# A change to a kernel

A Trainium2 kernel in raw Bass. Each change is traced through the code before it is run; then its result is given, and at the end why.

## The inputs

From the reference program:

~~~python
kernel_name = 'mk_seq_preln_d1_jaxref_r4_7a21b0'
_drawn_inputs = setup_inputs
def setup_inputs(seed: int=0):
    np.random.seed(seed)
    _w = jnp.asarray
    def _L0_attn_setup():
        import jax, jax.numpy as jnp
        import numpy as np
        N_EMBD = 256
        N_HEAD = 16
        HEAD = N_EMBD // N_HEAD
        key = jax.random.key(seed)
        ks = jax.random.split(key, 6)
        B, S = (4, 512)
        scale = 1.0 / np.sqrt(N_EMBD)
        return {'x': jax.random.normal(ks[0], (B, S, N_EMBD), dtype=jnp.float32), 'Wq': jax.random.normal(ks[1], (N_EMBD, N_EMBD), dtype=jnp.float32) * scale, 'Wk': jax.random.normal(ks[2], (N_EMBD, N_EMBD), dtype=jnp.float32) * scale, 'Wv': jax.random.normal(ks[3], (N_EMBD, N_EMBD), dtype=jnp.float32) * scale, 'Wo': jax.random.normal(ks[4], (N_EMBD, N_EMBD), dtype=jnp.float32) * scale, 'bo': jnp.zeros((N_EMBD,), dtype=jnp.float32)}
    _L0_attn_in = _L0_attn_setup()
    def _L0_ffn_setup():
        import jax, jax.numpy as jnp
        import numpy as np
        INT8_MAX = 127.0
        def _absmax_scale(x, axes):
            amax = jnp.max(jnp.abs(x), axis=axes, keepdims=True)
            return jnp.maximum(amax, 1e-12) / INT8_MAX
        key = jax.random.key(seed)
        k1, k2 = jax.random.split(key)
        lhs = jax.random.normal(k1, (4, 2048, 256), dtype=jnp.float32)
        rhs = jax.random.normal(k2, (256, 256), dtype=jnp.float32)
        return {'lhs': lhs, 'rhs': rhs}
    _L0_ffn_in = _L0_ffn_setup()
    _d = {'L0_attn_x': _L0_attn_in['x'], 'L0_attn_Wq': _L0_attn_in['Wq'], 'L0_attn_Wk': _L0_attn_in['Wk'], 'L0_attn_Wv': _L0_attn_in['Wv'], 'L0_attn_Wo': _L0_attn_in['Wo'], 'L0_attn_bo': _L0_attn_in['bo'], 'L0_ffn_rhs': _L0_ffn_in['rhs']}
    _x0 = _d['L0_attn_x']
    _d['L0_attn_x'] = jax.random.normal(jax.random.fold_in(jax.random.key(seed), 1), (4, 2048, 256), dtype=_x0.dtype)
    del _x0
    return _d
def setup_inputs(seed=0):
    import zlib
    import numpy as np
    out = dict(_drawn_inputs(seed))
    spreads = {'L0_attn_bo': (0.0, 0.1)}
    factors = {}
    for name, (base, spread) in spreads.items():
        noise = np.random.default_rng([zlib.crc32(name.encode()), seed]).standard_normal(out[name].shape)
        drawn = base * np.exp(spread * noise) if base else spread * noise
        out[name] = jnp.asarray(drawn.astype(out[name].dtype))
    for name, factor in factors.items():
        out[name] = (out[name] * factor).astype(out[name].dtype)
    return out
~~~

## The kernel

This version passes the check below. Parts that the changes do not touch are left out, as marked.

~~~python
import concourse.bass as bass
from concourse import mybir
from contextlib import ExitStack
F32 = mybir.dt.float32
BF16 = mybir.dt.bfloat16
ALU = mybir.AluOpType
ACT = mybir.ActivationFunctionType
AX = mybir.AxisListType
B, S, D = 4, 2048, 256
H, DH = 16, 16
P = 128
TOK = B * S
CH = 512
NCH = S // CH
TPC = CH // P
KC = D // P
G = 4
NG = H // G
ITS = B * NG
NT = S // P
PARTS = 3
TERMS = [(0, 0), (0, 1), (1, 0), (1, 1), (0, 2), (2, 0)]
ROWS = DH * len(TERMS)
STACK = ROWS + PARTS
NEG = -3.0e38
EPS = 1e-5
MAGIC = 12582912.0
SCALE = float(DH) ** -0.5
def chunk_pairs():
    return [(a, k) for k in reversed(range(NCH)) for a in reversed(range(k, NCH))]
MAX_ITEMS = [(h, a * TPC + t, k) for a, k in chunk_pairs() for t in range(TPC) for h in range(G)]
STEPS = [(c, kb) for c in reversed(range(NCH)) for kb in range(TPC * (c + 1))]
NMAX = len(MAX_ITEMS) + 2
NSTEP = len(STEPS)
LAG = 2
PRING = 4
def step_cols(c, kb):
    return max(0, kb - TPC * c) * P
def over_batches(eng, body):
    with eng.Fori(0, B - 1) as b:
        body(b, False)
    body(B - 1, True)
def hold(eng, sem, value, passed):
    eng.wait_ge(sem, value)
    eng.sem_inc(passed, 1)
def build(nc, x, Wq, Wk, Wv, Wo, bo, Wf, out):
    x_t = x.rearrange("b s d -> (b s) d")
    out_t = out.rearrange("b s d -> (b s) d")
    def dram(name, shape, dt):
        return nc.dram_tensor(name, shape, dt, kind="Internal").ap()
    qk_d = [dram("q_parts", (PARTS, B * D, S), BF16), dram("k_parts", (PARTS, B * D, S), BF16)]
    v_d = dram("v_ones", (ITS, P, NT, G * 32), F32)
    u_d = dram("unnormalised", (ITS * G, 32, S), F32)
    r_d = dram("inverse_sums", (ITS * G, S), F32)
    with ExitStack() as ctx:
        passed = {e: ctx.enter_context(nc.semaphore(f"passed_{e}")) for e in ("sp", "pool", "dve")}
        PS = ctx.enter_context(nc.psum_tensor("psum", [P, 8, 512], F32))
        identf = ctx.enter_context(nc.sbuf_tensor("identf", [P, P], F32))
        identb = ctx.enter_context(nc.sbuf_tensor("identb", [P, P], BF16))
        mask = ctx.enter_context(nc.sbuf_tensor("mask", [P, CH], F32))
        eps = ctx.enter_context(nc.sbuf_tensor("eps", [P, 1], F32))
        constants(nc, passed, identf, identb, mask, eps)
        project(nc, passed, x_t, Wq, Wk, Wv, qk_d, v_d, PS, identf, eps)
        attend(nc, passed, qk_d, v_d, u_d, r_d, PS, identb, mask)
        finish(nc, passed, x_t, Wo, bo, Wf, u_d, r_d, out_t, PS, identf, identb, eps)
def constants(nc, passed, identf, identb, mask, eps):
    with ExitStack() as ctx:
        set_ = ctx.enter_context(nc.semaphore("c_set"))
        done = ctx.enter_context(nc.semaphore("c_done"))
        block = ctx.enter_context(nc.Block())
        @block.gpsimd
        def _(pool):
            nc.gpsimd.memset(identf[:], 0.0).then_inc(set_, 1)
            nc.gpsimd.memset(identb[:], 0.0).then_inc(set_, 1)
            nc.gpsimd.memset(mask[:], 0.0).then_inc(set_, 1)
            nc.gpsimd.memset(eps[:], EPS).then_inc(done, 1)
            hold(pool, set_, 3, passed["pool"])
            for m in (identf, identb):
                nc.gpsimd.affine_select(out=m[:], in_=m[:], compare_op=ALU.not_equal, fill=1.0, base=0,
                                        pattern=[[-1, P]], channel_multiplier=1).then_inc(done, 1)
            nc.gpsimd.affine_select(out=mask[:, CH - P:], in_=mask[:, CH - P:], compare_op=ALU.is_ge, fill=NEG,
                                    base=0, pattern=[[-1, P]], channel_multiplier=1).then_inc(done, 1)
            hold(pool, done, 4, passed["pool"])
def project(nc, passed, x_t, Wq, Wk, Wv, qk_d, v_d, PS, identf, eps):
    ctx = ExitStack()
    with ctx:
        def sb(name, shape, dt=F32):
            return ctx.enter_context(nc.sbuf_tensor(name, shape, dt))
        def sem(name):
            return ctx.enter_context(nc.semaphore(name))
# ... lines 91 to 97 left out
        rstd = [sb(f"rstd{s}", [P, TPC]) for s in range(2)]
        part = [[sb(f"part{s}{i}", [P, 2, KC, CH], BF16) for i in range(PARTS)] for s in range(2)]
        rest = [sb(f"rest{s}", [P, 2, KC, CH]) for s in range(2)]
        vst = [sb(f"vst{s}", [P, TPC, H, 32]) for s in range(2)]
# ... lines 102 to 119 left out
        STORES = 2 * PARTS + NG
        block = ctx.enter_context(nc.Block())
        def ahead(b, c, k):
            return b + (c + k) // NCH, (c + k) % NCH
        @block.sync
        def _(sp):
            def load(b, c):
                sp.dma_start(xs[c % 2][:], x_t[bass.ds((b * NCH + c) * CH, CH), :]
                             .rearrange("(t p) d -> p t d", p=P)).then_inc(x_in[c % 2], 16)
            for s in range(2):
                sp.sem_inc(stored[s], 16)
            hold(sp, ones_set, 2, passed["sp"])
            load(0, 0)
            for t, src in zip(w, (Wq, Wk, Wv)):
                sp.dma_start(t[:], src.rearrange("(k p) n -> p k n", p=P)).then_inc(w_in, 16)
            load(0, 1)
            def batch(b, last):
                for c in range(NCH):
                    n, s = b * NCH + c, c % 2
                    if not (last and c + 2 >= NCH):
                        hold(sp, xn_ready, n + 1, passed["sp"])
                        load(*ahead(b, c, 2))
                    hold(sp, lo_ready, n * 2 + 2, passed["sp"])
                    for i in range(2):
                        for p in range(PARTS):
                            sp.dma_start(qk_d[i][p, bass.ds(b * D, D), c * CH:(c + 1) * CH]
                                         .rearrange("(o r) t -> r o t", r=P),
                                         part[s][p][:, i]).then_inc(stored[s], 16)
                    hold(sp, v_staged, n + 2, passed["sp"])
                    for g in range(NG):
                        sp.dma_start(v_d[bass.ds(b * NG + g, 1), :, c * TPC:(c + 1) * TPC, :]
                                     .rearrange("o p k d -> (o p) k d"),
                                     vst[s][:, :, g * G:(g + 1) * G, :].rearrange("p t h d -> p t (h d)")
                                     ).then_inc(stored[s], 16)
            over_batches(sp, batch)
            for s in range(2):
                hold(sp, stored[s], 16 + B * NCH // 2 * 16 * STORES, passed["sp"])
        @block.vector
        def _(dve):
            def layernorm(b, c):
                n, s = b * NCH + c, c % 2
                dve.wait_ge(tposed, n + 1)
                dve.wait_ge(x_in[s], (b * 2 + c // 2 + 1) * 16)
                for t in range(TPC):
                    i = nc.vector.bn_stats(stats[s][:, t, :], xs[s][:, t, :])
                i.then_inc(stats_done, 1)
                hold(dve, stats_done, n + 1, passed["dve"])
                for t in range(TPC):
                    i = nc.vector.bn_aggr(mv[s][:, t, :], stats[s][:, t, :])
                i.then_inc(var_ready, 1)
                dve.wait_ge(std_ready, n + 1)
                nc.vector.reciprocal(rstd[s][:], std[s][:]).then_inc(rstd_ready, 1)
                dve.wait_ge(rstd_ready, n + 1)
                for t in range(TPC):
                    i = nc.vector.tensor_scalar(xn[s][:, t, :], xs[s][:, t, :], mv[s][:, t, 0:1],
                                                rstd[s][:, t:t + 1], ALU.subtract, ALU.mult)
                i.then_inc(xn_ready, 1)
            def split(b, c):
                n, s = b * NCH + c, c % 2
                dve.wait_ge(stored[s], (b * 2 + c // 2) * (16 * STORES) + 16)
                for i in range(2):
                    dve.wait_ge(hi_ready, n * 2 + i + 1)
                    nc.vector.tensor_tensor(rest[s][:, i], PS[:, 2 + 2 * i:4 + 2 * i, :], part[s][0][:, i],
                                            ALU.subtract).then_inc(rest_ready, 1)
                for i in range(2):
                    dve.wait_ge(mid_ready, n * 2 + i + 1)
                    nc.vector.tensor_tensor(part[s][2][:, i], rest[s][:, i], part[s][1][:, i],
                                            ALU.subtract).then_inc(lo_ready, 1)
            for s in range(2):
                nc.vector.memset(vst[s][:, :, :, DH:32], 1.0).then_inc(ones_set, 1)
            dve.sem_inc(rest_ready, 2)
            layernorm(0, 0)
            def batch(b, last):
                for c in range(NCH):
                    if not (last and c + 1 >= NCH):
                        layernorm(*ahead(b, c, 1))
                    split(b, c)
            over_batches(dve, batch)
        @block.scalar
        def _(act):
            def root(b, c):
                n, s = b * NCH + c, c % 2
                act.wait_ge(var_ready, n + 1)
                nc.scalar.activation(std[s][:], mv[s][:, :, 1], ACT.Sqrt, bias=eps[:, 0:1]).then_inc(std_ready, 1)
            def take_xT(b, c):
                n, s = b * NCH + c, c % 2
                act.wait_ge(v_ready, n)
                act.wait_ge(tposed, n + 3)
                nc.scalar.copy(xnT[s][:], PS[:, 0:2, :]).then_inc(xT_ready, 1)
            act.sem_inc(v_staged, 1)
            root(0, 0)
            act.wait_ge(tposed, 3)
            nc.scalar.copy(xnT[0][:], PS[:, 0:2, :]).then_inc(xT_ready, 1)
            def batch(b, last):
                for c in range(NCH):
                    n, s = b * NCH + c, c % 2
                    more = not (last and c + 1 >= NCH)
                    if more:
                        root(*ahead(b, c, 1))
                    act.wait_ge(stored[s], (b * 2 + c // 2) * (16 * STORES) + 16)
                    for i in range(2):
                        act.wait_ge(qk_ready, n * 2 + i + 1)
                        nc.scalar.copy(part[s][0][:, i], PS[:, 2 + 2 * i:4 + 2 * i, :]).then_inc(hi_ready, 1)
                    if more:
                        take_xT(*ahead(b, c, 1))
                    for i in range(2):
                        act.wait_ge(rest_ready, n * 2 + i + 3)
                        nc.scalar.copy(part[s][1][:, i], rest[s][:, i]).then_inc(mid_ready, 1)
                    act.wait_ge(v_ready, n + 2)
                    nc.scalar.copy(vst[s][:, :, :, 0:DH],
                                   PS[:, 6:8, :].rearrange("p b (t h d) -> p (b t) h d", h=H, d=DH)
                                   ).then_inc(v_staged, 1)
            over_batches(act, batch)
        @block.tensor
        def _(pe):
            def transpose(b, c):
                n, s = b * NCH + c, c % 2
                pe.wait_ge(xn_ready, n + 1)
                for f in range(KC):
                    for t in range(TPC):
                        i = nc.tensor.transpose(PS[:, f, t * P:(t + 1) * P], xn[s][:, t, f * P:(f + 1) * P],
                                                identf[:])
                i.then_inc(tposed, 1)
            pe.sem_inc(tposed, 2)
            pe.sem_inc(v_ready, 1)
            transpose(0, 0)
            pe.wait_ge(w_in, 48)
            def batch(b, last):
                for c in range(NCH):
                    n, s = b * NCH + c, c % 2
                    pe.wait_ge(xT_ready, n + 1)
                    for i in range(2):
                        pe.wait_ge(rest_ready, n * 2 + i + 1)
                        for o in range(KC):
                            for k in range(KC):
                                m = nc.tensor.matmul(PS[:, 2 + 2 * i + o, :], w[i][:, k, o * P:(o + 1) * P],
                                                     xnT[s][:, k, :], start=k == 0, stop=k == KC - 1)
                        m.then_inc(qk_ready, 1)
                    if not (last and c + 1 >= NCH):
                        transpose(*ahead(b, c, 1))
                    pe.wait_ge(v_staged, n + 1)
                    for t in range(TPC):
                        for k in range(KC):
                            m = nc.tensor.matmul(PS[:, 6 + t // 2, (t % 2) * D:(t % 2 + 1) * D],
                                                 xnT[s][:, k, t * P:(t + 1) * P], w[2][:, k, :],
                                                 start=k == 0, stop=k == KC - 1)
                    m.then_inc(v_ready, 1)
            over_batches(pe, batch)
def attend(nc, passed, qk_d, v_d, u_d, r_d, PS, identb, mask):
    ctx = ExitStack()
    SN = G * S // P
    with ctx:
        def sb(name, shape, dt=F32):
            return ctx.enter_context(nc.sbuf_tensor(name, shape, dt))
        def sem(name):
            return ctx.enter_context(nc.semaphore(name))
        Q = [sb(f"Q{p}", [STACK, G, S], BF16) for p in range(2)]
        K = [sb(f"K{p}", [STACK, G, S], BF16) for p in range(2)]
        V = [sb(f"V{p}", [P, NT, G * 32]) for p in range(2)]
        prob = [sb(f"prob{s}", [P, G, CH]) for s in range(PRING)]
        ust = [sb(f"ust{s}", [P, CH]) for s in range(2)]
        junk = [sb(f"junk{s}", [P, CH], BF16) for s in range(3)]
        pmax = sb("pmax", [P, G, NT, NCH])
        negm = sb("negm", [P, 2, 2 * NT])
        negr = sb("negr", [P, 2, 2 * NT])
        mparts = sb("mparts", [P, 2, PARTS, 2 * NT], BF16)
        sums = sb("sums", [P, SN])
        inv = sb("inv", [P, SN])
        mT = sb("mT", [PARTS * 2 * NT, 2, P], BF16)
        chunk_in = [[sem(f"chunk_in{p}{c}") for c in range(NCH)] for p in range(2)]
        init = sem("init")
        mrows_in = sem("mrows_in")
        sums_in = sem("sums_in")
        inv_ready = sem("inv_ready")
        r_stored = sem("r_stored")
        s_ready = sem("s_ready")
        exp_done = sem("exp_done")
        masked = sem("masked")
        p_free = sem("p_free")
        u_ready = sem("u_ready")
        u_staged = sem("u_staged")
        u_stored = [sem(f"u_stored{s}") for s in range(2)]
        mx_ready = sem("mx_ready")
        mx_free = sem("mx_free")
        comb = sem("comb")
        mp_ready = sem("mp_ready")
        mT_ready = sem("mT_ready")
        LOADS = 2 * len(TERMS) + 1
        COMB = 4
        MROWS = 16 * 2 * PARTS
        block = ctx.enter_context(nc.Block())
        RING = 3
        SB, UB, MB = 0, RING, RING + 2
        NS = NSTEP * G
        def score_slot(p, i):
            return ((1 - p) * NS + i) % RING
        def last_user(p, i):
            n = (1 - p) * NS + i
            back = next(b for b in range(1, 2 * RING) if (n - b) % (2 * NS) % RING == score_slot(p, i))
            return i - back
        def iterations(eng, body, pairs=ITS // 2 - 1):
            body(0, 0)
            with eng.Fori(0, pairs) as j:
                body(j, 1)
                body(j + 1, 0)
            for it in range(2 * pairs + 1, ITS):
                body(it // 2, it % 2)
        def exists(j, p, k):
            return not isinstance(j, int) or 0 <= 2 * j + p + k < ITS
        def before(j, p):
            return (j, 0) if p == 1 else (j - 1, 1)
        def after(j, p):
            return (j, 1) if p == 0 else (j + 1, 0)
        @block.sync
        def _(sp):
            def load(j, p, c):
                it = j * 2 + p
                cols = slice(c * CH, (c + 1) * CH)
                for st, i in ((Q[p], 0), (K[p], 1)):
                    for t, term in enumerate(TERMS):
                        sp.dma_start(st[t * DH:(t + 1) * DH, :, cols],
                                     qk_d[i][term[i], bass.ds(it * (G * DH), G * DH), cols]
                                     .rearrange("(h d) t -> d h t", d=DH)).then_inc(chunk_in[p][c], 16)
                sp.dma_start(V[p][:, c * TPC:(c + 1) * TPC, :],
                             v_d[bass.ds(it, 1), :, c * TPC:(c + 1) * TPC, :]
                             .rearrange("o p k d -> (o p) k d")).then_inc(chunk_in[p][c], 16)
            def max_rows(j, p):
                it = j * 2 + p
                hold(sp, mT_ready, it + 1, passed["sp"])
                for a in range(2):
                    for i in range(PARTS):
                        sp.dma_start(Q[p][ROWS + i:ROWS + i + 1, 2 * a:2 * a + 2, :]
                                     .rearrange("p h (q n) -> p (h q) n", n=P),
                                     mT[i * 2 * NT:(i + 1) * 2 * NT, a, :]).then_inc(mrows_in, 16)
            def sums_to(it):
                hold(sp, r_stored, it * 16 + 16, passed["sp"])
                sp.dma_start(sums[:], u_d[bass.ds(it * G, G), DH, :].rearrange("h (a n) -> h a n", n=SN)
                             ).then_inc(sums_in, 16)
            def inverses_from(it):
                hold(sp, inv_ready, it + 1, passed["sp"])
                sp.dma_start(r_d[bass.ds(it * G, G), :].rearrange("h (a n) -> (h a) n", n=SN),
                             inv[:]).then_inc(r_stored, 16)
            sp.sem_inc(r_stored, 16)
            for s in range(2):
                sp.sem_inc(u_stored[s], 16)
            for p in range(2):
                for c in reversed(range(NCH)):
                    load(0, p, c)
            max_rows(0, 0)
            def body(j, p):
                it = j * 2 + p
                for ci, c in enumerate(reversed(range(NCH))):
                    hold(sp, u_staged, it * NCH + ci + 3, passed["sp"])
                    sp.dma_start(u_d[bass.ds(it * G, G), :, c * CH:(c + 1) * CH].rearrange("h r t -> (h r) t"),
                                 ust[ci % 2][:]).then_inc(u_stored[ci % 2], 16)
                    if exists(j, p, 2):
                        load(j + 1, p, c)
                    if ci == 0 and exists(j, p, -1):
                        for s in range(2):
                            hold(sp, u_stored[s], it * 32 + 16, passed["sp"])
                        sums_to(it - 1)
                    if ci == 1:
                        if exists(j, p, -1):
                            inverses_from(it - 1)
                        if exists(j, p, 1):
                            max_rows(*after(j, p))
            iterations(sp, body, ITS // 2 - 2)
            for s in range(2):
                hold(sp, u_stored[s], 16 + ITS * NCH // 2 * 16, passed["sp"])
            sums_to(ITS - 1)
            inverses_from(ITS - 1)
            hold(sp, r_stored, ITS * 16 + 16, passed["sp"])
        @block.tensor
        def _(pe):
            def max_tile(j, p, k):
                it = j * 2 + p
                pe.wait_ge(mx_free, it * NMAX + k + 1)
                bank = PS[:, MB + k % RING, :]
                if k >= len(MAX_ITEMS):
                    a = k - len(MAX_ITEMS)
                    if a == 0:
                        pe.wait_ge(mp_ready, it + 1)
                    nc.tensor.transpose(bank.bitcast(BF16)[0:PARTS * 2 * NT, 0:P],
                                        mparts[:, a].rearrange("p x q -> p (x q)"), identb[:]
                                        ).then_inc(mx_ready, 1)
                    return
                h, qt, kc = MAX_ITEMS[k]
                if k % (G * TPC) == 0:
                    for c in {qt // TPC, kc}:
                        pe.wait_ge(chunk_in[p][c], (j + 1) * (16 * LOADS))
                n = CH if kc < qt // TPC else (qt % TPC + 1) * P
                nc.tensor.matmul(bank[:, 0:n], Q[p][0:ROWS, h, qt * P:(qt + 1) * P],
                                 K[p][0:ROWS, h, kc * CH:kc * CH + n], start=True, stop=True
                                 ).then_inc(mx_ready, 1)
            def values(j, p, k):
                it = j * 2 + p
                c, kb = STEPS[k]
                lo = step_cols(c, kb)
                ci = NCH - 1 - c
                if kb == 0:
                    pe.wait_ge(u_staged, it * NCH + ci + 1)
                pe.wait_ge(exp_done, it * NS + (k + 1) * G + RING)
                if kb >= TPC * c:
                    pe.wait_ge(masked, it * NT + ci * TPC + kb - TPC * c + 1)
                last = kb == TPC * (c + 1) - 1
                for h in range(G):
                    m = nc.tensor.matmul(PS[32 * h:32 * h + 32, UB + ci % 2, lo:CH], V[p][:, kb, 32 * h:32 * h + 32],
                                         prob[k % PRING][:, h, 0:CH - lo], start=kb == 0, stop=last,
                                         skip_group_check=True)
                m.then_inc(p_free, 1)
            spread = 35
            cols = [CH - step_cols(*s) for s in STEPS]
            cost = [70 + (CH if k < q // TPC else (q % TPC + 1) * P) for h, q, k in MAX_ITEMS]
            upto = [sum(sum(cost[:n + 1]) * sum(cols[:spread]) <= sum(cost) * sum(cols[:k + 1])
                        for n in range(len(cost))) for k in range(NSTEP)]
            def body(j, p):
                it = j * 2 + p
                nj, np_ = after(j, p)
                more = exists(j, p, 1)
                pe.wait_ge(mrows_in, it * MROWS + MROWS)
                if not more:
                    for c in range(NCH):
                        pe.wait_ge(chunk_in[p][c], (j + 1) * (16 * LOADS))
                done = 0
                for k, (c, kb) in enumerate(STEPS):
                    todo = list(range(done, upto[k])) if more else []
                    done = upto[k]
                    if more and k == spread + 1:
                        todo += range(len(MAX_ITEMS), NMAX)
                    lo = step_cols(c, kb)
                    for h in range(G):
                        i = k * G + h
                        pe.wait_ge(exp_done, it * NS + last_user(p, i) + 1 + RING)
                        nc.tensor.matmul(PS[:, SB + score_slot(p, i), 0:CH - lo], K[p][:, h, kb * P:(kb + 1) * P],
                                         Q[p][:, h, c * CH + lo:(c + 1) * CH], start=True, stop=True
                                         ).then_inc(s_ready, 1)
                        if todo:
                            max_tile(nj, np_, todo.pop(0))
                        if h == 1:
                            if k >= LAG:
                                values(j, p, k - LAG)
                            elif exists(j, p, -1):
                                values(*before(j, p), NSTEP + k - LAG)
                    for i in todo:
                        max_tile(nj, np_, i)
                if not more:
                    for k in range(NSTEP - LAG, NSTEP):
                        values(j, p, k)
            pe.sem_inc(p_free, PRING)
            pe.wait_ge(init, 3)
            for k in range(NMAX):
                max_tile(0, 0, k)
            iterations(pe, body)
        @block.scalar
        def _(act):
            act.sem_inc(exp_done, RING)
            act.sem_inc(u_staged, 2)
            ends = [k for k, (c, kb) in enumerate(STEPS) if kb == TPC * (c + 1) - 1]
            def take(j, p, ci):
                it = j * 2 + p
                act.wait_ge(p_free, it * NSTEP + PRING + ends[ci] + 1)
                act.wait_ge(u_stored[ci % 2], it * 32 + ci // 2 * 16 + 16)
                nc.scalar.copy(ust[ci % 2][:], PS[:, UB + ci % 2, :]).then_inc(u_staged, 1)
            def body(j, p):
                it = j * 2 + p
                for k, (c, kb) in enumerate(STEPS):
                    n = CH - step_cols(c, kb)
                    act.wait_ge(p_free, it * NSTEP + k + 1)
                    for h in range(G):
                        i = k * G + h
                        act.wait_ge(s_ready, it * NS + i + 1)
                        nc.scalar.activation(prob[k % PRING][:, h, 0:n], PS[:, SB + score_slot(p, i), 0:n],
                                             ACT.Exp, scale=SCALE).then_inc(exp_done, 1)
                    if k - LAG in ends:
                        take(j, p, ends.index(k - LAG))
                    if k == LAG - 1 and exists(j, p, -1):
                        take(*before(j, p), NCH - 1)
                if not exists(j, p, 1):
                    take(j, p, NCH - 1)
            iterations(act, body)
        @block.gpsimd
        def _(pool):
            for p in range(2):
                nc.gpsimd.memset(K[p][ROWS:STACK, :, :], 1.0).then_inc(init, 1)
            def body(j, p):
                it = j * 2 + p
                for k, (c, kb) in enumerate(STEPS):
                    if kb < TPC * c:
                        continue
                    hold(pool, exp_done, it * NS + (k + 1) * G + RING, passed["pool"])
                    d = prob[k % PRING][:, :, 0:P]
                    nc.gpsimd.affine_select(out=d, in_=d, compare_op=ALU.is_ge, fill=0.0, base=0,
                                            pattern=[[0, G], [1, P]], channel_multiplier=-1).then_inc(masked, 1)
            iterations(pool, body)
        @block.vector
        def _(dve):
            def invert(it):
                dve.wait_ge(sums_in, it * 16 + 16)
                dve.wait_ge(r_stored, it * 16 + 16)
                nc.vector.reciprocal(inv[:], sums[:]).then_inc(inv_ready, 1)
            def maxima(j, p, sums_of=None):
                it = j * 2 + p
                n_diag = 0
                for k, (h, qt, kc) in enumerate(MAX_ITEMS):
                    if sums_of is not None and k == len(MAX_ITEMS) * 5 // 8:
                        invert(sums_of)
                    if kc < qt // TPC:
                        dve.wait_ge(mx_ready, it * NMAX + k + 1)
                    else:
                        hold(dve, mx_ready, it * NMAX + k + 1, passed["dve"])
                    bank = PS[:, MB + k % RING, :]
                    o = pmax[:, h, qt, kc:kc + 1]
                    if kc < qt // TPC:
                        nc.vector.tensor_reduce(o, bank, axis=AX.X, op=ALU.max).then_inc(mx_free, 1)
                    else:
                        n = (qt % TPC + 1) * P
                        nc.vector.tensor_tensor_reduce(out=junk[n_diag % 3][:, 0:n], in0=bank[:, 0:n],
                                                       in1=mask[:, CH - n:CH], scale=1.0, scalar=NEG, op0=ALU.add,
                                                       op1=ALU.max, accum_out=o).then_inc(mx_free, 1)
                        n_diag += 1
                dve.wait_ge(mx_free, it * NMAX + len(MAX_ITEMS) + RING)
                neg = negm[:].rearrange("p a q -> p (a q)")
                nc.vector.tensor_reduce(neg, pmax[:].rearrange("p h q c -> p (h q) c"), axis=AX.X, op=ALU.max,
                                        negate=True).then_inc(comb, 1)
                dve.wait_ge(comb, it * COMB + 1)
                nc.vector.tensor_copy(mparts[:, :, 0, :], negm[:]).then_inc(comb, 1)
                dve.wait_ge(comb, it * COMB + 2)
                nc.vector.tensor_tensor(negr[:], negm[:], mparts[:, :, 0, :], ALU.subtract).then_inc(comb, 1)
                dve.wait_ge(comb, it * COMB + 3)
                nc.vector.tensor_copy(mparts[:, :, 1, :], negr[:]).then_inc(comb, 1)
                dve.wait_ge(comb, it * COMB + 4)
                nc.vector.tensor_tensor(mparts[:, :, 2, :], negr[:], mparts[:, :, 1, :],
                                        ALU.subtract).then_inc(mp_ready, 1)
                if exists(j, p, -1):
                    dve.wait_ge(mrows_in, it * MROWS)
                for a in range(2):
                    k = len(MAX_ITEMS) + a
                    dve.wait_ge(mx_ready, it * NMAX + k + 1)
                    i = nc.vector.tensor_copy(mT[:, a, :],
                                              PS[:, MB + k % RING, :].bitcast(BF16)[0:PARTS * 2 * NT, 0:P])
                    i.then_inc(mx_free, 1)
                dve.wait_ge(mx_free, it * NMAX + NMAX + RING)
                dve.sem_inc(mT_ready, 1)
            dve.sem_inc(mx_free, RING)
            nc.vector.memset(pmax[:], NEG).then_inc(init, 1)
            dve.wait_ge(init, 3)
            maxima(0, 0)
            def body(j, p):
                prev = j * 2 + p - 1 if exists(j, p, -1) else None
                if exists(j, p, 1):
                    maxima(*after(j, p), sums_of=prev)
                else:
                    invert(prev)
            iterations(dve, body)
            invert(ITS - 1)
def finish(nc, passed, x_t, Wo, bo, Wf, u_d, r_d, out_t, PS, identf, identb, eps):
    ctx = ExitStack()
    with ctx:
        def sb(name, shape, dt=F32):
            return ctx.enter_context(nc.sbuf_tensor("f_" + name, shape, dt))
        def sem(name):
            return ctx.enter_context(nc.semaphore("f_" + name))
        wo = sb("wo", [P, KC, D])
        wf = sb("wf", [P, KC, D])
        wfT = sb("wfT", [P, KC, D])
        wqT = sb("wqT", [P, KC, D], BF16)
        wq = sb("wq", [P, KC, D], BF16)
        wamax = sb("wamax", [P, KC])
        wscale = sb("wscale", [P, KC])
        winv = sb("winv", [P, KC])
        wsb = sb("wsb", [P, KC, P])
        wsc = sb("wsc", [P, D])
        bo_in = sb("bo_in", [1, D])
        bo_rest = sb("bo_rest", [1, D])
        bo_row = sb("bo_row", [1, PARTS, 2, D], BF16)
        bo3 = sb("bo3", [PARTS, 2 * D], BF16)
        ones3 = sb("ones3", [PARTS, P], BF16)
        xs = [sb(f"x{s}", [P, TPC, D]) for s in range(4)]
        us = [sb(f"us{s}", [P, KC, CH]) for s in range(4)]
        rs = [sb(f"rs{s}", [P, KC, CH]) for s in range(4)]
        oT = [sb(f"oT{s}", [P, KC, CH]) for s in range(2)]
        x1 = [sb(f"x1{s}", [P, TPC, D]) for s in range(4)]
        hn = [sb(f"hn{s}", [P, TPC, D]) for s in range(2)]
        hq = [sb(f"hq{s}", [P, TPC, D]) for s in range(2)]
        hr = [sb(f"hr{s}", [P, TPC, D]) for s in range(2)]
        hi = [sb(f"hi{s}", [P, TPC, D], BF16) for s in range(2)]
        hT = [sb(f"hT{s}", [P, KC, CH], BF16) for s in range(2)]
# ... lines 607 to 639 left out
        LOADS = 1 + 2 * KC
        YB, TB, ZB = 0, 4, 6
        block = ctx.enter_context(nc.Block())
        def steps(eng, step, peeled=1):
            for c in range(NCH):
                step(-1, c)
            with eng.Fori(0, B - peeled) as b:
                for c in range(NCH):
                    step(b, c)
            for b in range(B - peeled, B):
                for c in range(NCH):
                    step(b, c)
        def ahead(b, c, k, do):
            b2, c2 = b + (c + k) // NCH, (c + k) % NCH
            if not isinstance(b2, int) or 0 <= b2 < B:
                do(b2, c2)
        @block.sync
        def _(sp):
            def load(b, c):
                n, s = b * NCH + c, c % 4
                hold(sp, x1_ready, n + 1, passed["sp"])
                hold(sp, y_ready, n + 1, passed["sp"])
                for o in range(KC):
                    heads = bass.ds(b * H + o * (P // DH), P // DH)
                    sp.dma_start(us[s][:, o, :], u_d[heads, 0:DH, c * CH:(c + 1) * CH]).then_inc(x_in[s], 16)
                    src = r_d[heads, c * CH:(c + 1) * CH].unsqueeze(1).to_broadcast([P // DH, DH, CH])
                    sp.dma_start(rs[s][:, o, :], src).then_inc(x_in[s], 16)
                sp.dma_start(xs[s][:], x_t[bass.ds(n * CH, CH), :]
                             .rearrange("(t p) d -> p t d", p=P)).then_inc(x_in[s], 16)
            def store(b, c):
                n, s = b * NCH + c, c % 2
                hold(sp, yo_ready, n + 5, passed["sp"])
                sp.dma_start(out_t[bass.ds(n * CH, CH), :].rearrange("(t p) d -> p t d", p=P),
                             yo[s][:]).then_inc(out_done[s], 16)
            sp.dma_start(wf[:], Wf.rearrange("(k p) n -> p k n", p=P)).then_inc(w_in, 16)
            sp.dma_start(bo_in[:], bo.rearrange("(o n) -> o n", o=1)).then_inc(w_in, 16)
            for s in range(2):
                sp.sem_inc(out_done[s], 16)
            load(0, 0)
            sp.dma_start(wo[:], Wo.rearrange("(k p) n -> p k n", p=P)).then_inc(w_in, 16)
            load(0, 1)
            hold(sp, bo_parts, 8, passed["sp"])
            sp.dma_start(bo3[:], bo_row[:].rearrange("o p h n -> o p (h n)")).then_inc(bo3_in, 16)
            def step(b, c):
                ahead(b, c, 0, store)
                ahead(b, c, 6, load)
            steps(sp, step, peeled=2)
            for s in range(2):
                hold(sp, out_done[s], 16 + B * NCH // 2 * 16, passed["sp"])
        @block.gpsimd
        def _(pool):
            def divide(b, c):
                n = b * NCH + c
                hold(pool, x_in[c % 4], (b + 1) * (16 * LOADS), passed["pool"])
                hold(pool, y_ready, n + 1, passed["pool"])
                nc.gpsimd.tensor_tensor(oT[c % 2][:], us[c % 4][:], rs[c % 4][:], ALU.mult).then_inc(oT_ready, 1)
            def residual(b, c):
                n, s = b * NCH + c, c % 2
                hold(pool, tmp_ready, n + 2, passed["pool"])
                hold(pool, out_done[s], (b * 2 + c // 2) * 16 + 16, passed["pool"])
                nc.gpsimd.tensor_tensor(yo[s][:], tmp[s][:], x1[c % 4][:], ALU.add).then_inc(yo_ready, 1)
            pool.sem_inc(oT_ready, 2)
            pool.sem_inc(yo_ready, 4)
            def step(b, c):
                ahead(b, c, 4, divide)
                ahead(b, c, 0, residual)
            steps(pool, step)
        @block.tensor
        def _(pe):
            def out_proj_half(b, c, second=False):
                n, s = b * NCH + c, c % 2
                if not second:
                    pe.wait_ge(x1_ready, n + 3)
                bank = PS[:, YB + 2 * s + second, :]
                nc.tensor.matmul(bank, ones3[:], bo3[:], start=True, stop=False,
                                 skip_group_check=True)
                if not second:
                    pe.wait_ge(oT_ready, n + 3)
                for t in range(2):
                    for k in range(KC):
                        m = nc.tensor.matmul(bank[:, t * D:(t + 1) * D],
                                             oT[s][:, k, (2 * second + t) * P:(2 * second + t + 1) * P], wo[:, k, :],
                                             start=False, stop=k == KC - 1, skip_group_check=True)
                if second:
                    m.then_inc(y_ready, 1)
            def transpose(b, c):
                n, s = b * NCH + c, c % 2
                pe.wait_ge(hi_ready, n + 1)
                pe.wait_ge(hT_ready, n + 1)
                for f in range(KC):
                    for t in range(TPC):
                        i = nc.tensor.transpose(
                            PS[:, TB, :].bitcast(BF16)[:, (f * TPC + t) * P:(f * TPC + t + 1) * P],
                            hi[s][:, t, f * P:(f + 1) * P], identb[:])
                i.then_inc(hT_ps, 1)
            def ffn(b, c):
                n, s = b * NCH + c, c % 2
                pe.wait_ge(hT_ready, n + 2)
                pe.wait_ge(tmp_ready, n + 1)
                for t in range(TPC):
                    for k in range(KC):
                        m = nc.tensor.matmul(PS[:, ZB + t // 2, (t % 2) * D:(t % 2 + 1) * D],
                                             hT[s][:, k, t * P:(t + 1) * P], wq[:, k, :],
                                             start=k == 0, stop=k == KC - 1)
                m.then_inc(z_ready, 1)
            pe.sem_inc(y_ready, 2)
            pe.wait_ge(w_in, 48)
            for o in range(KC):
                for k in range(KC):
                    i = nc.tensor.transpose(PS[:, TB + 1, o * D + k * P:o * D + (k + 1) * P],
                                            wf[:, k, o * P:(o + 1) * P], identf[:])
            i.then_inc(wpe, 1)
            pe.wait_ge(wt, 7)
            for k in range(KC):
                for o in range(KC):
                    i = nc.tensor.transpose(PS[:, ZB, :].bitcast(BF16)[:, k * D + o * P:k * D + (o + 1) * P],
                                            wqT[:, o, k * P:(k + 1) * P], identb[:])
            i.then_inc(wpe, 1)
            for o in range(KC):
                i = nc.tensor.matmul(PS[:, ZB + 1, o * P:(o + 1) * P], wsb[:, o, :], identf[:],
                                     start=True, stop=True)
            i.then_inc(wpe, 1)
            pe.wait_ge(bo3_in, 16)
            pe.wait_ge(wt, 9)
            def step(b, c):
                ahead(b, c, 0, transpose)
                ahead(b, c, 3, out_proj_half)
                ahead(b, c, 0, ffn)
                ahead(b, c, 3, lambda b, c: out_proj_half(b, c, True))
            steps(pe, step)
        @block.scalar
        def _(act):
            def root(b, c):
                n, s = b * NCH + c, c % 4
                act.wait_ge(var_ready, n + 1)
                nc.scalar.activation(std[s][:], mv[s][:, :, 1], ACT.Sqrt, bias=eps[:, 0:1]).then_inc(std_ready, 1)
            def normalise(b, c):
                n, s = b * NCH + c, c % 4
                act.wait_ge(shift_ready, n + 1)
                for t in range(TPC):
                    i = nc.scalar.activation(hn[c % 2][:, t, :], x1[s][:, t, :], ACT.Identity,
                                             scale=rstd[s][:, t:t + 1], bias=shift[s][:, t:t + 1])
                i.then_inc(hn_ready, 1)
            def over_scale(b, c):
                n, s = b * NCH + c, c % 4
                act.wait_ge(inv_ready, n + 1)
                for t in range(TPC):
                    i = nc.scalar.activation(hq[c % 2][:, t, :], hn[c % 2][:, t, :], ACT.Copy,
                                             scale=inv[s][:, t:t + 1])
                i.then_inc(hq_ready, 1)
            def take_hT(b, c):
                n, s = b * NCH + c, c % 2
                act.wait_ge(hT_ps, n + 1)
                nc.scalar.copy(hT[s][:].rearrange("p k t -> p (k t)"),
                               PS[:, TB, :].bitcast(BF16)).then_inc(hT_ready, 1)
            act.sem_inc(hT_ready, 1)
            def step(b, c):
                ahead(b, c, 0, take_hT)
                ahead(b, c, 2, root)
                ahead(b, c, 1, over_scale)
                ahead(b, c, 2, normalise)
            steps(act, step)
        @block.vector
        def _(dve):
            dve.sem_inc(x1_ready, 4)
            dve.sem_inc(tmp_ready, 1)
            nc.vector.memset(ones3[:], 1.0).then_inc(bo_parts, 1)
            dve.wait_ge(w_in, 48)
# ... lines 808 to 857 left out
            def one_over_std(b, c):
                n, s = b * NCH + c, c % 4
                dve.wait_ge(std_ready, n + 1)
                nc.vector.reciprocal(rstd[s][:], std[s][:]).then_inc(rstd_ready, 1)
                dve.wait_ge(rstd_ready, n + 1)
                nc.vector.scalar_tensor_tensor(out=shift[s][:], in0=mv[s][:, :, 0], scalar=-1.0, in1=rstd[s][:],
                                               op0=ALU.mult, op1=ALU.mult).then_inc(shift_ready, 1)
# ... lines 865 to 874 left out
            def integers(b, c):
                n, s = b * NCH + c, c % 2
                dve.wait_ge(hq_ready, n + 1)
                nc.vector.tensor_scalar(hr[s][:], hq[s][:], MAGIC, MAGIC - 127.0, ALU.add, ALU.max
                                        ).then_inc(rounded, 1)
                dve.wait_ge(rounded, n + 1)
                nc.vector.tensor_scalar(hi[s][:], hr[s][:], MAGIC + 127.0, MAGIC, ALU.min, ALU.subtract
                                        ).then_inc(hi_ready, 1)
            def scaled(b, c):
                n, s = b * NCH + c, c % 2
                dve.wait_ge(z_ready, n + 1)
                dve.wait_ge(yo_ready, n + 3)
                for t in range(TPC):
                    i = nc.vector.scalar_tensor_tensor(
                        out=tmp[s][:, t, :], in0=PS[:, ZB + t // 2, (t % 2) * D:(t % 2 + 1) * D],
                        scalar=scale[c % 4][:, t:t + 1], in1=wsc[:], op0=ALU.mult, op1=ALU.mult)
                i.then_inc(tmp_ready, 1)
            def step(b, c):
                ahead(b, c, 2, add_x)
                ahead(b, c, 1, row_scales)
                ahead(b, c, 2, one_over_std)
                ahead(b, c, 0, scaled)
                ahead(b, c, 1, integers)
            steps(dve, step)
_INS = ['L0_attn_x', 'L0_attn_Wq', 'L0_attn_Wk', 'L0_attn_Wv', 'L0_attn_Wo', 'L0_attn_bo', 'L0_ffn_rhs']
def kernel(**inputs):
# ... lines 901 to 906 left out
    for name in _INS:
        a = _np.ascontiguousarray(inputs[name])
        arrays[f"in_{name}"] = a
        args.append(nc.dram_tensor(f"in_{name}", a.shape, _mybir.dt.from_np(a.dtype), kind="ExternalInput").ap())
    out = nc.dram_tensor("out_0", (B, S, D), F32, kind="ExternalOutput").ap()
    build(nc, *args, out)
    r = _run(nc, [arrays], core_ids=[0])
    return r.results[0]["out_0"]
~~~

## The check

Each version is built for the chip and then run in the instruction-level simulator with its race detector on. The run must end, and the outputs must be finite and agree with the reference within bounds. A version can fail by a data race, a semaphore race, a deadlock, NaN or inf, wrong values, a read of memory that it has not written, or a refusal by the build. The simulator fills memory that was never written with NaN and refuses most reads of bytes that still belong to an earlier tile.

## Change 1, to the kernel above

~~~diff
--- before.py
+++ after.py
@@ -34,6 +34,8 @@
 NSTEP = len(STEPS)
 LAG = 2
 PRING = 4
+SPREAD = 35
+EARLY = 24
 def step_cols(c, kb):
     return max(0, kb - TPC * c) * P
 def over_batches(eng, body):
@@ -278,7 +280,7 @@
         V = [sb(f"V{p}", [P, NT, G * 32]) for p in range(2)]
         prob = [sb(f"prob{s}", [P, G, CH]) for s in range(PRING)]
         ust = [sb(f"ust{s}", [P, CH]) for s in range(2)]
-        junk = [sb(f"junk{s}", [P, CH], BF16) for s in range(3)]
+        junk = [sb(f"junk{s}", [P, CH], BF16) for s in range(NCH)]
         pmax = sb("pmax", [P, G, NT, NCH])
         negm = sb("negm", [P, 2, 2 * NT])
         negr = sb("negr", [P, 2, 2 * NT])
@@ -308,8 +310,9 @@
         COMB = 4
         MROWS = 16 * 2 * PARTS
         block = ctx.enter_context(nc.Block())
-        RING = 3
-        SB, UB, MB = 0, RING, RING + 2
+        RING, UBANKS = 3, 1
+        MRING = 8 - RING - UBANKS
+        SB, UB, MB = 0, RING, RING + UBANKS
         NS = NSTEP * G
         def score_slot(p, i):
             return ((1 - p) * NS + i) % RING
@@ -317,6 +320,9 @@
             n = (1 - p) * NS + i
             back = next(b for b in range(1, 2 * RING) if (n - b) % (2 * NS) % RING == score_slot(p, i))
             return i - back
+        def max_slot(p, k):
+            assert 2 * NMAX % MRING == 0
+            return MB + (p * NMAX + k) % MRING
         def iterations(eng, body, pairs=ITS // 2 - 1):
             body(0, 0)
             with eng.Fori(0, pairs) as j:
@@ -394,7 +400,7 @@
             def max_tile(j, p, k):
                 it = j * 2 + p
                 pe.wait_ge(mx_free, it * NMAX + k + 1)
-                bank = PS[:, MB + k % RING, :]
+                bank = PS[:, max_slot(p, k), :]
                 if k >= len(MAX_ITEMS):
                     a = k - len(MAX_ITEMS)
                     if a == 0:
@@ -417,35 +423,40 @@
                 lo = step_cols(c, kb)
                 ci = NCH - 1 - c
                 if kb == 0:
-                    pe.wait_ge(u_staged, it * NCH + ci + 1)
+                    pe.wait_ge(u_staged, it * NCH + ci + 3 - UBANKS)
                 pe.wait_ge(exp_done, it * NS + (k + 1) * G + RING)
                 if kb >= TPC * c:
                     pe.wait_ge(masked, it * NT + ci * TPC + kb - TPC * c + 1)
                 last = kb == TPC * (c + 1) - 1
                 for h in range(G):
-                    m = nc.tensor.matmul(PS[32 * h:32 * h + 32, UB + ci % 2, lo:CH], V[p][:, kb, 32 * h:32 * h + 32],
+                    m = nc.tensor.matmul(PS[32 * h:32 * h + 32, UB + ci % UBANKS, lo:CH], V[p][:, kb, 32 * h:32 * h + 32],
                                          prob[k % PRING][:, h, 0:CH - lo], start=kb == 0, stop=last,
                                          skip_group_check=True)
                 m.then_inc(p_free, 1)
-            spread = 35
             cols = [CH - step_cols(*s) for s in STEPS]
             cost = [70 + (CH if k < q // TPC else (q % TPC + 1) * P) for h, q, k in MAX_ITEMS]
-            upto = [sum(sum(cost[:n + 1]) * sum(cols[:spread]) <= sum(cost) * sum(cols[:k + 1])
-                        for n in range(len(cost))) for k in range(NSTEP)]
+            upto = [EARLY + sum(sum(cost[EARLY:n + 1]) * sum(cols[:SPREAD]) <= sum(cost[EARLY:]) * sum(cols[:k + 1])
+                                for n in range(EARLY, len(cost))) for k in range(NSTEP)]
             def body(j, p):
                 it = j * 2 + p
                 nj, np_ = after(j, p)
                 more = exists(j, p, 1)
+                early = list(range(EARLY)) if exists(j, p, 2) else []
                 pe.wait_ge(mrows_in, it * MROWS + MROWS)
                 if not more:
                     for c in range(NCH):
                         pe.wait_ge(chunk_in[p][c], (j + 1) * (16 * LOADS))
-                done = 0
+                done = EARLY
                 for k, (c, kb) in enumerate(STEPS):
                     todo = list(range(done, upto[k])) if more else []
                     done = upto[k]
-                    if more and k == spread + 1:
+                    if more and k == SPREAD + 1:
                         todo += range(len(MAX_ITEMS), NMAX)
+                    todo = [(nj, np_, i) for i in todo]
+                    if k > SPREAD + 1:
+                        n = -(-len(early) // (NSTEP - k))
+                        todo += [(j + 1, p, i) for i in early[:n]]
+                        early = early[n:]
                     lo = step_cols(c, kb)
                     for h in range(G):
                         i = k * G + h
@@ -454,14 +465,14 @@
                                          Q[p][:, h, c * CH + lo:(c + 1) * CH], start=True, stop=True
                                          ).then_inc(s_ready, 1)
                         if todo:
-                            max_tile(nj, np_, todo.pop(0))
+                            max_tile(*todo.pop(0))
                         if h == 1:
                             if k >= LAG:
                                 values(j, p, k - LAG)
                             elif exists(j, p, -1):
                                 values(*before(j, p), NSTEP + k - LAG)
                     for i in todo:
-                        max_tile(nj, np_, i)
+                        max_tile(*i)
                 if not more:
                     for k in range(NSTEP - LAG, NSTEP):
                         values(j, p, k)
@@ -469,7 +480,9 @@
             pe.wait_ge(init, 3)
             for k in range(NMAX):
                 max_tile(0, 0, k)
-            iterations(pe, body)
+            for k in range(EARLY):
+                max_tile(0, 1, k)
+            iterations(pe, body, ITS // 2 - 2)
         @block.scalar
         def _(act):
             act.sem_inc(exp_done, RING)
@@ -479,7 +492,7 @@
                 it = j * 2 + p
                 act.wait_ge(p_free, it * NSTEP + PRING + ends[ci] + 1)
                 act.wait_ge(u_stored[ci % 2], it * 32 + ci // 2 * 16 + 16)
-                nc.scalar.copy(ust[ci % 2][:], PS[:, UB + ci % 2, :]).then_inc(u_staged, 1)
+                nc.scalar.copy(ust[ci % 2][:], PS[:, UB + ci % UBANKS, :]).then_inc(u_staged, 1)
             def body(j, p):
                 it = j * 2 + p
                 for k, (c, kb) in enumerate(STEPS):
@@ -527,17 +540,17 @@
                         dve.wait_ge(mx_ready, it * NMAX + k + 1)
                     else:
                         hold(dve, mx_ready, it * NMAX + k + 1, passed["dve"])
-                    bank = PS[:, MB + k % RING, :]
+                    bank = PS[:, max_slot(p, k), :]
                     o = pmax[:, h, qt, kc:kc + 1]
                     if kc < qt // TPC:
                         nc.vector.tensor_reduce(o, bank, axis=AX.X, op=ALU.max).then_inc(mx_free, 1)
                     else:
                         n = (qt % TPC + 1) * P
-                        nc.vector.tensor_tensor_reduce(out=junk[n_diag % 3][:, 0:n], in0=bank[:, 0:n],
+                        nc.vector.tensor_tensor_reduce(out=junk[n_diag % len(junk)][:, 0:n], in0=bank[:, 0:n],
                                                        in1=mask[:, CH - n:CH], scale=1.0, scalar=NEG, op0=ALU.add,
                                                        op1=ALU.max, accum_out=o).then_inc(mx_free, 1)
                         n_diag += 1
-                dve.wait_ge(mx_free, it * NMAX + len(MAX_ITEMS) + RING)
+                dve.wait_ge(mx_free, it * NMAX + len(MAX_ITEMS) + MRING)
                 neg = negm[:].rearrange("p a q -> p (a q)")
                 nc.vector.tensor_reduce(neg, pmax[:].rearrange("p h q c -> p (h q) c"), axis=AX.X, op=ALU.max,
                                         negate=True).then_inc(comb, 1)
@@ -556,11 +569,11 @@
                     k = len(MAX_ITEMS) + a
                     dve.wait_ge(mx_ready, it * NMAX + k + 1)
                     i = nc.vector.tensor_copy(mT[:, a, :],
-                                              PS[:, MB + k % RING, :].bitcast(BF16)[0:PARTS * 2 * NT, 0:P])
+                                              PS[:, max_slot(p, k), :].bitcast(BF16)[0:PARTS * 2 * NT, 0:P])
                     i.then_inc(mx_free, 1)
-                dve.wait_ge(mx_free, it * NMAX + NMAX + RING)
+                dve.wait_ge(mx_free, it * NMAX + NMAX + MRING)
                 dve.sem_inc(mT_ready, 1)
-            dve.sem_inc(mx_free, RING)
+            dve.sem_inc(mx_free, MRING)
             nc.vector.memset(pmax[:], NEG).then_inc(init, 1)
             dve.wait_ge(init, 3)
             maxima(0, 0)
~~~

### Trace

1. The diff, hunk by hunk.
- Constants: adds `SPREAD = 35` and `EARLY = 24`.
- `junk`: three buffers become `NCH` = 4.
- Banks: `RING, UBANKS = 3, 1` and `MRING` = 4. Scores use banks 0-2, `UB` is 3 and `MB` is 4-7.
- `max_slot(p, k)`: adds a bank index with an assert.
- `max_tile`: takes its bank from `max_slot`.
- `values`: waits on `u_staged` for `it*NCH + ci + 3 - UBANKS` and writes bank `UB + ci % UBANKS`.
- `upto`, `body`: 24 tiles of the iteration two ahead are issued at the end of a body; the normal tiles start at 24.
- Prologue: 24 tiles of iteration 1 are issued, and the PE loop has two fewer unrolled iterations (`ITS // 2 - 2`).
- `take`: reads the single U bank.
- Vector: `max_slot`, `len(junk)`, and `MRING` in the `mx_free` counts.

2. Sizes. `chunk_pairs()` gives 10 pairs, so `MAX_ITEMS` is 160 and `NMAX` 162. `STEPS` is 16+12+8+4 = 40, `NS` is 160 and `ITS` is 16. The assert holds: 324 % 4 = 0. Hence `(p*162+k) % 4` equals the global tile number n = it*162+k modulo 4, in loop and unrolled code alike. Last bank is 7. `junk` grows by 1 KiB per partition; the large attend tensors (Q, K, V, prob, ust, junk) make about 120 KiB, so space is no issue.

3. Does the max ring order PE writes against Vector reads? PE does `pe.wait_ge(mx_free, it * NMAX + k + 1)`; Vector starts with `dve.sem_inc(mx_free, MRING)`. For n = 4 the value 5 requires one release, tile 0, which had the same bank. For n = 162 (it 1, k 0), 163 requires 159 releases, tiles 0..158; 158 % 4 = 2 and 162 % 4 = 2. For n = 164, 165 requires 161 releases, so the `mT` copy of tile 160 has finished. Bank-for-bank this is exact, provided PE issues tiles in global order.

4. Is the PE order global? Prologue: iteration 0 tiles 0..161, then iteration 1 tiles 0..23. Body 0 starts at `done = EARLY`. At k = 34, `sum(cols[:35])` appears on both sides, so all 136 remaining terms count and `upto[34]` is 160. At k = 36 tiles 160 and 161 are added. At k = 37, 38, 39, n is ceil(24/3) = 8, ceil(16/2) = 8, 8/1 = 8. Iteration 2 tiles 0..23 thus follow iteration 1 tile 161, and body 1 continues at 24. Order is held.

5. The ends. PE's `Fori(0, 6)` covers iterations 1..12, then 13, 14, 15 are unrolled. The bound is exclusive, as `over_batches` with `body(B - 1, True)` shows. Symbolic `exists` is True, correct up to 12+2 = 14. Iteration 13 issues early tiles of 15. Iteration 14 has `early = []`, yet `more` is true and tiles 24..161 of 15 follow. Iteration 15 has `more` false and both lists empty. With the old pairs count, 14 would have been symbolic with a false early list; the new count avoids that.

6. Do early tiles read loaded data? Items 0..15 are pair (3,3), 16..31 pair (3,2). `max_tile(j + 1, p, i)` at k = 0 waits `chunk_in[p][3]` for (j+2)*208, at k = 16 also chunk 2. SP's `load(j + 1, p, c)` for chunk 3 is issued in body `it` at ci = 0 and for chunk 2 at ci = 1. Tiles 24..31 of the next body reuse the chunks waited for at k = 16; k = 32 waits anew. In the prologue both parities are loaded before `max_rows(0, 0)`. Early reads use rows 0..95, while `max_rows` writes rows 96..98, so those do not overlap. The loads of iteration it+4 follow `u_staged` of it+2, which depends on later PE matmuls.

7. Can PE at step 39 wait for a load that waits for PE? The chunk 2 load needs `hold(sp, u_staged, it*4 + 4)`: the `take` of ci = 1 at ACT step 29, fed by PE step 29. Before it SP holds `u_stored` of the previous iteration and `r_stored` from inverses issued in body it-1. `max_rows` of it+1, which holds `mT_ready`, comes after that load. No cycle.

8. Can Vector's `invert(sums_of)` at item 100 block the ring? The sums DMA is issued after the ci = 0 take, needing PE step 17 and its `values` of step 15. With Vector stuck before item 100, PE stalls at item 104. Tile cost after 24 is 69936; at step 16 the share 7936/16000 gives 34688, so `upto[16]` is 94; `upto[17]` is 98 and `upto[18]` is 101. Step 17 issues completely before the stall, so ACT reaches its take. This margin is only a few steps, but it suffices.

9. One U bank. `values` at kb = 0 waits it*4+ci+2, with `act.sem_inc(u_staged, 2)`: it 0, ci 0 needs 2, already there; ci 1 needs 3, the take of ci 0 complete. The take waits `p_free` of it*40+4+16, which implies step 15's matmuls finished; the PSUM page of the Trainium skill says matmuls complete in program order. So reader and writer of bank 3 alternate. `start` at kb = 0 covers columns from lo = 0 in each head's own quadrant.

10. Does this wait deadlock? PE asks at step 18 with `values` 16; ACT takes after its step 17, needing scores already issued at PE step 17. At step 38 the ci = 2 take (ACT step 37) needs `u_stored[0]` of ci = 0, stored before SP reaches `max_rows`. Across iterations, `values` 0 at step 2 waits for the ci = 3 take, done by ACT at step 1 after PE's `values` 39 at step 1; its `u_stored[1]` comes from ci = 1, also issued before `max_rows`. All close.

11. `junk` write after write: diagonal op n waits `mx_ready` n+1, so PE had passed `mx_free` n+1, so Vector op n-4 is complete. Reuse is four diagonals back, exactly n-4 within a run. With three buffers this ring would have left a gap; four closes it. The count 64 per iteration keeps the modulus.

12. `pmax` under early work: Vector starts maxima of it+2 only after its own `comb` waits and `dve.wait_ge(mx_free, it * NMAX + NMAX + MRING)`, so the combining reduce has finished. `mT` still waits `mrows_in` of the previous iteration, which PE required at body start, so early tiles at step 37 find Vector free to move.

13. Operands stay legal: same instructions, PSUM bank indices 3..7, the bf16 transpose with unit step. The omitted lines in `project` and `finish` are untouched by the diff.

14. Weighing. No fault was found. The riskiest access is the early read of `Q[p]`/`K[p]` chunks 3 and 2 two iterations ahead, closed by `pe.wait_ge(chunk_in[p][c], (j + 1) * (16 * LOADS))` with j+1 passed in; next is the single U bank, closed by `u_staged` at `+ 3 - UBANKS`. The forecast is a pass, with residual doubt for a slot or wait cycle not traced.

Verdict before the run: it passes the check (chance of passing: 89 in 100).

### Result

The version passed the check.

## Why change 1 passed

A near version deadlocked:

~~~text
DeadlockException: Deadlock detected!
simulate(): machine quiescent with 8 timeline(s) still parked — deadlock:
  The program has branches, so an instruction said to be still to come may never run.
  Core 0: PE is stuck at I-6260 (Matmult, kernel.py:417): chunk_in03 (Sem128) is 1664 and must be >= 1872. Everything found on this core that adds to it has run; SP I-1666 (DMACopy, kernel.py:349) is the last in program order.
[cut]
~~~

From that version to this one:

~~~diff
--- before.py
+++ after.py
@@ -483,5 +483,5 @@
             for k in range(EARLY):
                 max_tile(0, 1, k)
-            iterations(pe, body)
+            iterations(pe, body, ITS // 2 - 2)
         @block.scalar
         def _(act):
~~~

The easiest place to break was the end of the PE loop. `early = list(range(EARLY)) if exists(j, p, 2) else []` is decided while the code is traced, and `exists` returns true for any loop variable (`not isinstance(j, int)`). A body inside the `Fori` therefore always issues tiles for the iteration two ahead.

`iterations(pe, body, ITS // 2 - 2)` keeps this right. The loop's j is 0..5 and covers iterations 1..12, which look ahead to 14 at most. Iterations 13, 14 and 15 are unrolled with integer j, so 14 and 15 get an empty list.

The near version had `iterations(pe, body)`: j is 0..6 and the loop covers iterations 1..14. Iteration 14 then issues early tiles of iteration 16, which does not exist. Tile 0 is called with j = 8 and waits on `chunk_in[0][3]` for (8 + 1) * 208 = 1872. SP loads parity 0 only for j = 0..7, which gives 8 * 208 = 1664. The message reports these two values for `chunk_in03` and says that everything found that adds to it has run.

The rule, that a body under a symbolic loop must look ahead only to iterations whose loads are issued, comes from the code and is confirmed by the message.

On a chip. No chip run of this version is shown, and a pass in the simulator leaves that open.

The trace in hindsight. Step 5 decided it: it lists the looped iterations 1..12, the unrolled 13..15, and says that the old count would leave 14 symbolic.

Step 1 is false in "two fewer unrolled iterations": the loop loses two iterations (1..14 becomes 1..12) and the unrolled tail after it grows from one (15) to three (13, 14, 15). Step 5 has this right.

Recounted and holding are the ring waits, the cost sum 69936, the `upto` values 94, 98 and 101, the take steps 17, 29 and 37, and the 208 per load group. The pass settles, for the simulator, the wait cycles of steps 7, 8 and 10. No step rests on left-out lines.

To carry over. When a change makes a looped body work further ahead, check the last looped trip by hand: a guard that is always true for a symbolic index needs at least as many last iterations peeled as the look-ahead reaches, or a wait asks for loads that are never issued.
